# A change to a kernel

A Trainium2 kernel in raw Bass. Each change is traced through the code before it is run; then its result is given, and at the end why.

## The kernel

This version passes the check below. Parts that the changes do not touch are left out, as marked.

~~~python
from contextlib import ExitStack
import concourse.bass as bass
from concourse import mybir
F32 = mybir.dt.float32
F32R = mybir.dt.float32r
F16 = mybir.dt.float16
I32 = mybir.dt.int32
ALU = mybir.AluOpType
ACT = mybir.ActivationFunctionType
AX = mybir.AxisListType
P = 128
EPS = 1e-5
TO_INTEGER = 1.5 * 2.0 ** 23
def gnn_layer(nc, x, src, dst, etype, ew, W_self, b_self, W_rel, b_rel, ln1_g, ln1_b, ln2_g, ln2_b,
              W1, b1, W2, b2, out):
    N, D = x.shape
    E = src.shape[0]
    R = W_rel.shape[0]
    F = W1.shape[1]
    KD = D // P
    KF = F // P
    NT = 5
    TN = N // NT
    TP = TN + TN % 2
# ... lines 25 to 50 stand in the diff
    STAGES = 3
    WRING = 3
    RING = 2
    FG = [(0, 3 * TP), (3 * TP, 2 * TP)]
    UB = 6
    WARM = 28
    SUM_ROWS = [0, 32, 64]
    BK = SUM_ROWS[-1] + TR
    base = nc.sbuf_base + (-nc.sbuf_base) % 64
    def sb(name, shape, dt, kb):
        return nc.alloc_sbuf_tensor_at(name, shape, dt, offset=base + int(kb * 1024))
    T_hi = sb("T_hi", [P, R, NT, D], F32R, 0)
# ... lines 63 to 66 left out
    AT = [[sb("AT0_hi", [P, TR, TN], F32R, 132), sb("AT0_lo", [P, TR, TN], F32R, 142)],
          [sb("AT1_hi", [P, TR, TN], F32R, 112), sb("AT1_lo", [P, TR, TN], F32R, 122)]]
    x1 = sb("x1", [P, NT, D], F32, 152)
# ... lines 70 to 103 stand in the diff
    W1_hi = sb("W1_hi", [P, KD, F], F32R, 168)
    W1_lo = sb("W1_lo", [P, KD, F], F32R, 112)
    W2_hi = sb("W2_hi", [P, KF, D], F32R, 64)
# ... lines 107 to 117 left out
    mv = small[:, 30:40].rearrange("p (c s) -> p c s", s=2)
    rstd = small[:, 40:45]
    nmr = small[:, 45:50]
# ... lines 121 to 128 stand in the diff
    mv1 = small[:, 140:150].rearrange("p (c s) -> p c s", s=2)
    ve1 = small[:, 150:155]
    rs1 = small[:, 155:160]
    st2 = small[:, 100:112].rearrange("p (c s) -> p c s", s=6)
    mv2 = small[:, 112:116].rearrange("p (c s) -> p c s", s=2)
    ve2 = small[:, 116:118]
# ... lines 135 to 145 stand in the diff
    with ctx:
# ... lines 147 to 153 stand in the diff
        stage_in = [sem(f"stage_in{i}") for i in range(STAGES)]
# ... lines 155 to 157 left out
        iotas = sem("iotas")
        blk_iotas = sem("blk_iotas")
# ... lines 160 to 162 left out
        wmax_in = sem("wmax_in")
# ... lines 164 to 176 stand in the diff
        xstat = sem("xstat")
# ... lines 178 to 185 left out
        hT_b = sem("hT_b")
# ... lines 187 to 190 left out
        T_b = sem("T_b")
# ... lines 192 to 199 stand in the diff
        gen_in = sem("gen_in")
        gen_used = sem("gen_used")
# ... lines 202 to 261 left out
        def block_used(engine, b):
            n, i = b // HB, b % HB
            if i in LAST:
                engine.wait_ge(A_ps, group_of(n, LAST.index(i)))
            else:
                engine.wait_ge(blk_used, (HB - NG) * n + i - len([j for j in LAST if j < i]) + 1)
# ... lines 268 to 271 left out
        def h_bank(c):
            return ps[:, NT + c % 2, :]
# ... lines 274 to 282 stand in the diff
            return ps[:, [2, 3, 4][c % 3], :]
        @block.sync
        def _(sp):
            def load_x(c):
                for p0, p1 in SPANS:
                    sp.dma_start(x1[p0:p1, c, :], x[c * TN + p0:c * TN + p1, :]).then_inc(x_in[c], 16)
# ... lines 289 to 292 left out
            def sums_by_relation(c):
                sp.wait_ge(A_a, group_of(c, NG - 1))
                sp.wait_ge(A_b, group_of(c, NG - 1))
                if c >= 2:
                    sp.wait_ge(agg_ps, c - 1)
                for row, half in zip(SUM_ROWS, (0, 1, 0)):
                    sp.dma_start(f32(sums[row:row + TR, c % 2, :]),
                                 f32(AT[c % 2][half][SUMS:SUMS + 1, :, :])).then_inc(sums_in[c % 2], 16)
            load_x(0)
            load_x(1)
# ... lines 303 to 308 stand in the diff
                row = vec.rearrange("(a d) -> a d", a=1)
                sp.dma_start(buf[:, :], row.broadcast_to([P, D])).then_inc(consts_in, 16)
            with nc.allow_non_contiguous_dma("bias by partition"):
# ... lines 312 to 319 stand in the diff
            for u in range(U_REL, U_REL + STAGES):
# ... lines 321 to 329 left out
            for buf, vec in ((g2_bc, ln2_g), (b2_bc, ln2_b), (bf2_bc, b2)):
                row = vec.rearrange("(a d) -> a d", a=1)
# ... lines 332 to 336 left out
            for i in range(2):
                sp.wait_ge(out_done[i], ROWS_IN * len(range(i, NT, 2)))
        @block.gpsimd
        def _(pool):
            chain = [0]
            def link(ins):
                chain[0] += 1
# ... lines 344 to 351 stand in the diff
            g.memset(ones[:, :], 1.0).then_inc(blk_iotas, 1)
# ... lines 353 to 362 stand in the diff
            pool.wait_ge(xstat, 1)
# ... lines 364 to 377 stand in the diff
                pool.wait_ge(ln1_s, c + 1)
                g.tensor_tensor(rs1[0:TN, c:c + 1], ve1[0:TN, c:c + 1], mhalf[0:TN, 0:1], ALU.pow).then_inc(ln1_r, 1)
            for c in range(NT):
                b = c % 2
                pool.wait_ge(ln2_v, c + 1)
                link(g.tensor_scalar(ve2[0:TN, b:b + 1], mv2[0:TN, b, 1:2], EPS, None, ALU.add))
                g.tensor_tensor(rs2[0:TN, b:b + 1], ve2[0:TN, b:b + 1], mhalf[0:TN, 0:1], ALU.pow).then_inc(ln2_r, 1)
# ... lines 385 to 394 stand in the diff
                    unit_read(act, u - WRING)
# ... lines 396 to 399 left out
                a.copy(units[u][1], stage_view(u)).then_inc(w_hi, 1)
# ... lines 401 to 410 left out
            def A_high(n, g):
# ... lines 412 to 418 left out
                a.copy(AT[n % 2][0][:, :, i0 * BW:(i0 + nb) * BW].rearrange("p q (i d) -> p i q d", i=nb),
                       A_banks(g)[:, :, 0:TR * BW].rearrange("p i (q d) -> p i q d", q=TR)).then_inc(A_a, 1)
            def turn_act(c):
                act.wait_ge(xT_ps, c + 1)
                a.copy(x1T_hi[:, :, c, 0:TN],
# ... lines 424 to 431 stand in the diff
            h_of(1)
# ... lines 433 to 437 left out
            hT_high(2)
# ... lines 439 to 452 stand in the diff
                if 5 + 2 * r < U_REL:
# ... lines 454 to 493 left out
        def _(dve):
            v = nc.vector
            chain = [0]
            def link(ins):
                chain[0] += 1
                ins.then_inc(dchain, 1)
                dve.wait_ge(dchain, chain[0])
# ... lines 501 to 509 stand in the diff
            def row_means(c0, c1):
                for c in range(c0, c1):
                    i = v.bn_aggr(mv[0:TN, c, :], stats[0:TN, c, :])
                i.then_inc(xstat, 1)
            def x_nmr(c0, c1):
                v.scalar_tensor_tensor(out=nmr[:, c0:c1], in0=mv[:, c0:c1, 0], scalar=-1.0, in1=rstd[:, c0:c1],
                                       op0=ALU.mult, op1=ALU.mult).then_inc(xnmr, 1)
            def hT_low(c):
                dve.wait_ge(hT_a, c + 1)
                v.tensor_tensor(hT_all[:, :, 1, :, c, :],
# ... lines 520 to 540 stand in the diff
            row_stats(3)
# ... lines 542 to 555 stand in the diff
            link(v.reciprocal(scale, pow2))
# ... lines 557 to 649 stand in the diff
# ... lines 650 to 652 left out
                hi, lo = AT[n % 2]
# ... lines 654 to 682 left out
            def ln1_apply(c):
                row = x1[0:TN, c, :]
# ... lines 685 to 689 left out
                v.scalar_tensor_tensor(out=row, in0=row, scalar=rs1[0:TN, c:c + 1], in1=b1_bc[0:TN, :],
                                       op0=ALU.mult, op1=ALU.add).then_inc(x1_in, 1)
            def turn_low(c):
                dve.wait_ge(xT_a, c + 1)
                v.tensor_tensor(x1T_lo[:, :, c, 0:TN],
                                TURN.rearrange("p (k m) -> p k m", k=KD)[:, :, 0:TN],
                                f32(x1T_hi[:, :, c, 0:TN]), ALU.subtract).then_inc(xT_b, 1)
# ... lines 697 to 746 stand in the diff
# ... lines 747 to 756 left out
# ... lines 757 to 763 stand in the diff
# ... lines 764 to 771 left out
                for t in range(NT):
# ... lines 773 to 779 stand in the diff
                block(12)
                block(13)
# ... lines 782 to 788 stand in the diff
# ... lines 789 to 792 left out
# ... lines 793 to 799 stand in the diff
# ... lines 800 to 809 left out
# ... lines 810 to 815 stand in the diff
# ... lines 816 to 871 left out
        def _(pe):
            def mm(o, l, r, start, stop=False):
                return nc.tensor.matmul(o, l, r, start=start, stop=stop, skip_group_check=True)
# ... lines 875 to 882 left out
            def unit_product(u, s):
                half, w = u % 2, wring[:, u % WRING, :, :, :]
# ... lines 885 to 893 left out
                for k in range(2):
                    hi, lo = hT_all[:, half, 0, k, s, :], hT_all[:, half, 1, k, s, :]
# ... lines 896 to 899 left out
            def build(b):
                i = b % HB
                if i in GROUPS[0]:
                    if b >= HB:
                        pe.wait_ge(A_b, group_of(b // HB - 1, NG - 1))
                else:
                    pe.wait_ge(A_b, group_of(b // HB, 0))
# ... lines 907 to 937 stand in the diff
# ... lines 938 to 944 left out
            def aggregate_hi(c, pairs):
                o = agg_bank(c)[0:TN]
                for q in pairs:
                    r, s = q // NT, q % NT
                    if q == 0:
                        pe.wait_ge(A_a, group_of(c, NG - 1))
                        if c >= 2:
# ... lines 952 to 958 stand in the diff
                o = agg_bank(c)[0:TN]
                for q in pairs:
# ... lines 961 to 967 stand in the diff
# ... lines 968 to 973 left out
                mm(DEG[0:TN, 0:2], w, sum_ones[0:BK, :], True, True).then_inc(deg_ps, 1)
            def cols_of(t, k, c0, n):
                return t[:, k, :, :].rearrange("p c m -> p (c m)")[:, c0:c0 + n]
# ... lines 977 to 988 stand in the diff
# ... lines 989 to 995 left out
# ... lines 996 to 1011 stand in the diff
            def relation_half(u):
# ... lines 1013 to 1016 left out
# ... lines 1017 to 1032 stand in the diff
                    if not general_path:
                        build(b)
# ... lines 1035 to 1080 left out
            for g in range(len(FG)):
                c0, n = FG[g]
                if g == 1:
                    pe.wait_ge(xT_b, NT)
                for f in range(KF):
# ... lines 1086 to 1098 left out
                    for k in range(KD):
                        last = mm(o, W1_lo[:, k, f * P:(f + 1) * P], cols_of(x1T_hi, k, c0, n), False, k == KD - 1)
# ... lines 1101 to 1103 left out
            for c in range(NT):
# ... lines 1105 to 1110 left out
                for f in range(KF):
# ... lines 1112 to 1114 left out
                    last = mm(o, uh, W2_lo[:, f, :], False, f == KF - 1)
# ... lines 1116 to 1134 left out
~~~

## The check

Each version is built for the chip and then run in the instruction-level simulator with its race detector on. The run must end, and the outputs must be finite and agree with the reference within bounds. A version can fail by a data race, a semaphore race, a deadlock, NaN or inf, wrong values, a read of memory that it has not written, or a refusal by the build. The simulator fills memory that was never written with NaN and refuses most reads of bytes that still belong to an earlier tile.

## Change 1, to the kernel above

~~~diff
--- before.py
+++ after.py
@@ -25,26 +25,29 @@
     TR = NT * R
     SPANS = [(0, TN - TN % 16), (TN - TN % 16, TN)]
     ROWS_IN = 16 * len(SPANS)
-    EK = TN
-    ET = E // EK
-    EG = 3
-    EP = ET // EG
+    EC = E // TN
+    ES = 33
+    EG = EC // ES
+    EK = P
+    EW = ES * (EG - 1) + EK
+    assert EC * TN == E and EG * ES == EC
     BW = 25
     HB = TN // BW
     NB = NT * HB
-    SL = 8
+    SW = 2
+    SL = -(-BW // SW)
+    NS = NB * SL
+    SLOT_COLS = [(SW * j, min(BW, SW * (j + 1))) for j in range(SL)]
     GROUPS = [[0, 1, 2], [3, 4]]
     NG = len(GROUPS)
     LG = max(len(blocks) for blocks in GROUPS)
-    RATE, LAG, LEAD = 3.75, 6.0, 6.0
-    WINDOW = [(max(0, -int((LAG - RATE * j) // 1)), min(BW, int((RATE * j + LEAD) // 1) + 1)) for j in range(SL)]
-    WD = max(hi - lo for lo, hi in WINDOW)
-    WD += WD % 2
-    W0 = [min(lo, BW - WD) for lo, _ in WINDOW]
-    R_STEP, KEY0 = 93, 34
-    T_STEP = 3 * EK
-    assert R_STEP * R <= T_STEP and T_STEP * NT <= 2048 and KEY0 + BW < R_STEP
-    assert EK * ET == E and EG * EP == ET and TN * NT == N and BW * HB == TN and TR * BW <= 512
+    ROW0 = R * N // 2
+    K_STEP = SW + 2
+    G_STEP = BW + 2
+    FAR = 2000
+    NF = 4
+    assert ROW0 <= 1250 and G_STEP * TR <= 2048 and NS <= 512
+    assert TN * NT == N and BW * HB == TN and TR * BW <= 512 and SW % 2 == 0
     SUMS = TN + 1
     OW = SUMS
     UC = 1024
@@ -70,34 +73,36 @@
     bself_bc = sb("bself_bc", [P, D], F32, 162)
     g1_bc = sb("g1_bc", [P, D], F32, 164)
     b1_bc = sb("b1_bc", [P, D], F32, 166)
-    wp = sb("wp", [P, RING, 2, SL, P], F16, 168)
-    keq = sb("keq", [P, RING, SL, TR, WD], F16, 176)
-    iota_win = sb("iota_win", [P, SL, TR, WD], F16, 184.75)
-    eqp = sb("eqp", [P, SL, P], F16, 189.25)
-    fields = sb("fields", [P, 5, ET + SL], F32, 191.25)
-    slot = sb("slot", [P, 4, SL, 2], F16, 194.75)
+    eqp = sb("eqp", [P, RING, SL, P], F16, 168)
+    kw = sb("kw", [P, RING, 2, SL, TR, SW], F16, 174.5)
+    keq = sb("keq", [P, SL, TR, SW], F16, 178.75)
+    pairs = sb("pairs", [P, NF, NS, 2], F16, 180)
+    gfields = sb("gfields", [P, 5, EC], F32, 185.25)
+    iota_gen = sb("iota_gen", [P, TR, BW], F16, 188.5)
+    iota_q = sb("iota_q", [P, TR, SW], F16, 189.5)
+    gkeys = sb("gkeys", [P, TR, BW], F16, 189.75)
+    ghot = sb("ghot", [P, P], F16, 190.75)
+    gw = sb("gw", [P, 2, P], F16, 191)
     brel = sb("brel", [P, D], F32R, 200)
     ident = sb("ident", [P, P], F32, 202.5)
     ones = sb("ones", [P, P], F32, 203)
     small = sb("small", [P, 192], F32, 203.5)
-    key_off = sb("key_off", [P, NB, 4], F32, 204.25)
-    f_i32 = sb("f_i32", [P, NB + 8], I32, 204.75)
+    f_i32 = sb("f_i32", [P, 8], I32, 204.25)
     iota_p = sb("iota_p", [P, P], F16, 205)
     zeros = sb("zeros", [P, 64], F16, 205.25)
     sum_ones = sb("sum_ones", [P, 2], F32R, 205.40625)
     sums = sb("sums", [P, 2, TN], F32R, 205.5)
-    raw = sb("raw", [EP, 4, EG * EK], I32, 60)
-    TF = sb("TF", [EP, 5, EG * EK], F32, 66)
-    w16 = sb("w16", [EP, EG * EK], F16, 73.5)
-    iota_blk = sb("iota_blk", [P, NB], F32, 74.25)
-    ind = sb("ind", [EP, EG, NB], F32, 74.5)
-    ov = sb("ov", [EP, EG, NB], F32, 75)
-    uu = sb("uu", [EP, EG, NB], F32, 75.5)
-    from_min = sb("from_min", [EP, EG, NB], F32, 76)
-    from_max = sb("from_max", [EP, EG, NB], F32, 76.5)
-    away = sb("away", [EP, EG, NB], F32, 77)
-    miss = sb("miss", [EP, 5, EG, NB], F32, 77.5)
-    fcol = sb("fcol", [P, NB], F32, 79)
+    raw = sb("raw", [P, NF, EW], I32, 60)
+    DF = sb("DF", [P, NF, EW + EW % 2], F16, 64.25)
+    ahead = sb("ahead", [P, EG + 1, NS], F16, 66.5)
+    chosen = sb("chosen", [P, EG, NS], F16, 70.5)
+    slot_d = sb("slot_d", [P, NS], F16, 73.75)
+    Qt = sb("Qt", [P, NS], F32, 74.5)
+    drt = sb("drt", [P, NS], F32, 76)
+    inside = sb("inside", [P, NS], F32, 77.5)
+    wid = sb("wid", [P, NS], F16, 79)
+    step_tmp = sb("step_tmp", [P, EW], F32, 56)
+    order = sb("order", [P, EC], F32, 57.25)
     brel_raw = sb("brel_raw", [P, D], F32, 58)
     x1T_hi = sb("x1T_hi", [P, KD, NT, TP], F32R, 80)
     x1T_lo = sb("x1T_lo", [P, KD, NT, TP], F32R, 90)
@@ -121,8 +126,7 @@
     mhalf = small[:, 50:55]
     var_e = small[:, 55:60]
     rdeg = small[:, 60:65]
-    dmin = small[0:EP, 65:65 + EG]
-    dmax = small[0:EP, 68:68 + EG]
+    edge_d = small[0:TN, 65:65 + EG + 1]
     bf1 = small[:, 76:76 + KF]
     st1 = small[:, 84:90]
     nm1 = small[:, 94:95]
@@ -135,11 +139,11 @@
     rs2 = small[:, 118:120]
     gslot = small[:, 124:129]
     gkey = small[:, 129:130]
-    negt = small[0:EP, 132:132 + EG]
-    vsum = small[0:EP, 135:136]
-    wmax = small[0:EP, 136:137]
+    vsum = small[:, 132:134]
+    wmax = small[0:TN, 136:137]
     pow2 = small[:, 137:138]
     scale = small[:, 138:139]
+    vdiff = small[:, 160:161]
     ps = nc.alloc_psum_tensor("ps", [P, 8, 512], F32)
     hT_all = hT[:, :, 0:4 * NT * TN].rearrange("p h (a k c m) -> p h a k c m", a=2, k=2, c=NT)
     ctx = ExitStack()
@@ -147,7 +151,9 @@
         def sem(name):
             return ctx.enter_context(nc.semaphore(name))
         dst_in = sem("dst_in")
-        edges_in = sem("edges_in")
+        w_in = sem("w_in")
+        src_in = sem("src_in")
+        tails = sem("tails")
         x_in = [sem(f"x_in{c}") for c in range(NT)]
         consts_in = sem("consts_in")
         brel_in = sem("brel_in")
@@ -164,13 +170,13 @@
         wsum_ps = sem("wsum_ps")
         scale_in = sem("scale_in")
         w_high_in = sem("w_high_in")
-        efields = sem("efields")
         dsts = sem("dsts")
-        eT = sem("eT")
-        find = sem("find")
-        fcnt = sem("fcnt")
-        first_in = sem("first_in")
-        turned = sem("turned")
+        srcs = sem("srcs")
+        w_low_in = sem("w_low_in")
+        choice = sem("choice")
+        picked = sem("picked")
+        keyed = sem("keyed")
+        w_pairs = sem("w_pairs")
         viol = sem("viol")
         vcnt = sem("vcnt")
         regs_in = sem("regs_in")
@@ -192,8 +198,8 @@
         brel_hi = sem("brel_hi")
         brel_lo = sem("brel_lo")
         xpad = sem("xpad")
-        picked = sem("picked")
         eq_in = sem("eq_in")
+        key_in = sem("key_in")
         blk_in = sem("blk_in")
         blk_used = sem("blk_used")
         gen_m = sem("gen_m")
@@ -274,9 +280,11 @@
         def agg_bank(c):
             return ps[:, c % 2, :]
         DEG, TURN = ps[:, 2, :], ps[:, 3, :]
-        FIRSTS, WSUM = ps[:, 7, 0:NB], ps[:, 7, 64:65]
-        FIELDS = [ps[0:EK, 7, 0:3 * ET], ps[0:EK, 6, 0:2 * ET]]
-        COUNT = ps[:, 7, 504:505]
+        WSUM = ps[:, 7, 511:512]
+        COUNT = ps[:, 7, 504:506]
+        F_ps, D_ps, WH_ps = ps[0:EK, NT, 0:NS], ps[0:EK, NT + 1, 0:NS], ps[0:EK, NT + 2, 0:NS]
+        LH = (NS + 1) // 2
+        WL_ps = [ps[0:EK, NT, NS:NS + LH], ps[0:EK, NT + 1, NS:NS + NS - LH]]
         def U_bank(i):
             return ps[:, [4, 5, 6, 7, 1, 0][i % UB], :]
         def ybank(c):
@@ -303,6 +311,10 @@
             load(0)
             for c in range(2, NT):
                 load_x(c)
+            for f, vec in ((0, src), (2, etype)):
+                flat = vec.rearrange("(p e) -> p e", p=TN)
+                sp.dma_start(raw[0:TN, f, 0:EC], flat).then_inc(src_in, 16)
+                sp.dma_start(raw[0:TN - 1, f, EC:EW], flat[1:TN, 0:EW - EC]).then_inc(src_in, 16)
             load(1)
             load(2)
             for buf, vec in ((bself_bc, b_self), (g1_bc, ln1_g), (b1_bc, ln1_b)):
@@ -312,8 +324,9 @@
                 sp.dma_start(bf1, b1.rearrange("(f p) -> p f", p=P)).then_inc(consts_in, 16)
             sp.wait_ge(blk_iotas, 1)
             for row in SUM_ROWS:
-                for t in range(NT):
-                    sp.dma_start(brel_raw[row + t * R:row + (t + 1) * R, :], b_rel).then_inc(brel_in, 16)
+                for r in range(R):
+                    sp.dma_start(brel_raw[row + r * NT:row + (r + 1) * NT, :],
+                                 b_rel[r:r + 1, :].broadcast_to([NT, D])).then_inc(brel_in, 16)
             for u in range(STAGES, U_REL):
                 load(u)
             sums_by_relation(0)
@@ -344,8 +357,9 @@
                 ins.then_inc(pchain, 1)
                 pool.wait_ge(pchain, chain[0])
             g = nc.gpsimd
-            g.iota(iota_blk[:, :], [[BW, NB]], base=0, channel_multiplier=0, allow_small_or_imprecise_dtypes=True)
-            g.iota(negt, [[-1, EG]], base=0, channel_multiplier=-EG, allow_small_or_imprecise_dtypes=True)
+            g.memset(raw[:, 1, EC:EW], FAR)
+            g.memset(raw[:, 0, EC:EW], 0)
+            g.memset(raw[:, 2:4, EC:EW], 0).then_inc(tails, 1)
             g.memset(mhalf, -0.5)
             g.memset(f32(sums[:, :, :]), 0.0)
             g.memset(brel_raw[:, :], 0.0)
@@ -353,10 +367,11 @@
             link(g.memset(ident[:, :], 0.0))
             g.affine_select(out=ident[:, :], in_=ident[:, :], compare_op=ALU.not_equal, fill=1.0, base=0,
                             pattern=[[-1, P]], channel_multiplier=1).then_inc(blk_iotas, 1)
-            link(g.memset(key_off[:, :, :], 0.0))
-            g.iota(key_off[:, :, 1], [[BW, NB]], base=-KEY0, channel_multiplier=0,
-                   allow_small_or_imprecise_dtypes=True)
-            g.iota(iota_p[:, :], [[1, P]], base=0, channel_multiplier=0, allow_small_or_imprecise_dtypes=True)
+            g.iota(slot_d[:, :], [[BW, NB], [SW, SL]], base=0, channel_multiplier=0,
+                   allow_small_or_imprecise_dtypes=True).then_inc(iotas, 1)
+            g.iota(iota_p[:, :], [[1, P]], base=-ROW0, channel_multiplier=0, allow_small_or_imprecise_dtypes=True)
+            link(g.memset(wid[:, :], float(SW)))
+            g.memset(wid[:, :].rearrange("p (b j) -> p b j", j=SL)[:, :, SL - 1:SL], float(SLOT_COLS[-1][1] - SLOT_COLS[-1][0]))
             def x_rstd(c0, c1):
                 link(g.tensor_scalar(var_e[:, c0:c1], mv[:, c0:c1, 1], EPS, None, ALU.add))
                 g.tensor_tensor(rstd[:, c0:c1], var_e[:, c0:c1], mhalf[:, c0:c1], ALU.pow).then_inc(xrstd, 1)
@@ -364,14 +379,15 @@
             x_rstd(0, 2)
             pool.wait_ge(xstat, 2)
             x_rstd(2, NT)
-            link(g.memset(eqp[:, :, OW:P], 0.0))
-            g.memset(eqp[:, :, SUMS:SUMS + 1], 1.0)
+            link(g.memset(eqp[:, :, :, OW:P], 0.0))
+            g.memset(eqp[:, :, :, SUMS:SUMS + 1], 1.0)
+            link(g.memset(ghot[:, :], 0.0))
+            g.memset(ghot[:, SUMS:SUMS + 1], 1.0)
             g.memset(zeros[:, :], 0.0)
-            for j in range(SL):
-                i = g.iota(iota_win[:, j, :, :].rearrange("p (t r) d -> p t r d", t=NT),
-                           [[T_STEP, NT], [R_STEP, R], [1, WD]], base=W0[j] + KEY0, channel_multiplier=0,
-                           allow_small_or_imprecise_dtypes=True)
-            i.then_inc(iotas, 1)
+            g.iota(iota_gen[:, :, :], [[G_STEP, TR], [1, BW]], base=0, channel_multiplier=0,
+                   allow_small_or_imprecise_dtypes=True)
+            g.iota(iota_q[:, :, :], [[K_STEP, TR], [1, SW]], base=0, channel_multiplier=0,
+                   allow_small_or_imprecise_dtypes=True).then_inc(iotas, 1)
             for c in range(NT):
                 pool.wait_ge(ln1_v, c + 1)
                 g.tensor_scalar(ve1[0:TN, c:c + 1], mv1[0:TN, c, 1:2], EPS, None, ALU.add).then_inc(ln1_s, 1)
@@ -385,10 +401,11 @@
         @block.scalar
         def _(act):
             a = nc.scalar
-            act.dma_start(raw[:, 1, :], dst.rearrange("(p e) -> p e", p=EP)).then_inc(dst_in, 16)
-            act.dma_start(raw[:, 3, :], ew.bitcast(I32).rearrange("(p e) -> p e", p=EP)).then_inc(edges_in, 16)
-            act.dma_start(raw[:, 0, :], src.rearrange("(p e) -> p e", p=EP)).then_inc(edges_in, 16)
-            act.dma_start(raw[:, 2, :], etype.rearrange("(p e) -> p e", p=EP)).then_inc(edges_in, 16)
+            act.wait_ge(tails, 1)
+            for f, vec, signal in ((1, dst, dst_in), (3, ew.bitcast(I32), w_in)):
+                flat = vec.rearrange("(p e) -> p e", p=TN)
+                act.dma_start(raw[0:TN, f, 0:EC], flat).then_inc(signal, 16)
+                act.dma_start(raw[0:TN - 1, f, EC:EW], flat[1:TN, 0:EW - EC]).then_inc(signal, 16)
             def high_part(u):
                 act.wait_ge(stage_in[u % STAGES], 16 * (u // STAGES + 1))
                 if WRING <= u < U_REL:
@@ -424,8 +441,8 @@
                        TURN.rearrange("p (k m) -> p k m", k=KD)[:, :, 0:TN]).then_inc(xT_a, 1)
             act.wait_ge(blk_iotas, 1)
             a.activation(nm1, ones[:, 0:1], ACT.Relu).then_inc(table_in, 1)
-            act.wait_ge(dst_in, 16)
-            a.copy(TF[:, 4, :], raw[:, 1, :]).then_inc(dsts, 1)
+            act.wait_ge(dst_in, 16 * 2)
+            a.copy(DF[0:TN, 1, 0:EW], raw[0:TN, 1, :]).then_inc(dsts, 1)
             high_part(0)
             act.wait_ge(xnmr, 1)
             h_of(0)
@@ -439,14 +456,18 @@
             h_of(4)
             hT_high(3)
             act.wait_ge(scale_in, 1)
-            a.mul(w16[:, :], raw[:, 3, :].bitcast(F32), scale[0:EP]).then_inc(w_high_in, 1)
+            a.mul(DF[0:TN, 2, 0:EW], raw[0:TN, 3, :].bitcast(F32), scale[0:TN]).then_inc(w_high_in, 1)
             hT_high(4)
-            act.wait_ge(w_high_in, 1)
-            a.copy(TF[:, 2, :], w16[:, :]).then_inc(w_high_in, 1)
             high_part(1)
             high_part(2)
-            act.wait_ge(brel_in, 16 * len(SUM_ROWS) * NT)
+            act.wait_ge(brel_in, 16 * len(SUM_ROWS) * R)
             a.copy(brel[0:BK, :], brel_raw[0:BK, :]).then_inc(brel_hi, 1)
+            act.wait_ge(picked, 2)
+            a.copy(pairs[0:EK, 2, :, :], WH_ps.unsqueeze(2).broadcast_to([EK, NS, 2]))
+            for half, s0 in enumerate((0, LH)):
+                n = LH if half == 0 else NS - LH
+                i = a.copy(pairs[0:EK, 3, s0:s0 + n, :], WL_ps[half].unsqueeze(2).broadcast_to([EK, n, 2]))
+            i.then_inc(w_pairs, 1)
             high_part(3)
             high_part(4)
             for r in range(R):
@@ -501,9 +522,6 @@
             def low_part(u):
                 dve.wait_ge(w_hi, u + 1)
                 v.tensor_tensor(units[u][2], stage_view(u), f32(units[u][1]), ALU.subtract).then_inc(w_lo, 1)
-            def firsts(n):
-                return [dve.value_load(f_i32[0:1, HB * n + i:HB * n + i + 1], min_val=0, max_val=ET)
-                        for i in range(HB)]
             def row_stats(c):
                 dve.wait_ge(x_in[c], ROWS_IN)
                 return v.bn_stats(stats[0:TN, c, :], x1[0:TN, c, :])
@@ -520,21 +538,17 @@
                                 h_bank(c).rearrange("p (h k m) -> p h k m", h=2, k=2)[:, :, :, 0:TN],
                                 f32(hT_all[:, :, 0, :, c, :]), ALU.subtract).then_inc(hT_b, 1)
             link(v.memset(small[:, 0:45], 0.0))
-            v.memset(fields[:, :, ET:ET + SL], -5000.0)
             v.memset(f32(sum_ones[0:SUM_ROWS[2], :]), 1.0)
             v.memset(f32(sum_ones[SUM_ROWS[2]:P, :]), 0.0)
             i = row_stats(0)
-            dve.wait_ge(dst_in, 16)
-            dst_t = raw[:, 1, :].rearrange("p (g e) -> p g e", g=EG)
-            link(v.tensor_reduce(dmax, dst_t, AX.X, ALU.max))
-            dve.wait_ge(blk_iotas, 1)
-            blk3 = iota_blk[0:EP, :].unsqueeze(1).broadcast_to([EP, EG, NB])
-            dmax3 = dmax.unsqueeze(2).broadcast_to([EP, EG, NB])
-            v.tensor_tensor(ind[:, :, :], blk3, dmax3, ALU.is_gt).then_inc(find, 1)
+            dve.wait_ge(dst_in, 16 * 2)
+            link(v.tensor_copy(edge_d, raw[0:TN, 1, 0:ES * (EG + 1)].rearrange("p (j e) -> p j e", e=ES)[:, :, 0]))
+            link(v.memset(edge_d[0:1, 0:1], -1.0))
             link(row_stats(1))
             row_means(0, 2)
-            dve.wait_ge(edges_in, 16 * 3)
-            v.tensor_reduce(wmax, raw[:, 3, :].bitcast(F32), AX.X, ALU.max, apply_absolute_value=True).then_inc(wmax_in, 1)
+            dve.wait_ge(w_in, 16 * 2)
+            v.tensor_reduce(wmax, raw[0:TN, 3, 0:EC].bitcast(F32), AX.X, ALU.max,
+                            apply_absolute_value=True).then_inc(wmax_in, 1)
             row_stats(2)
             dve.wait_ge(xrstd, 1)
             x_nmr(0, 2)
@@ -542,14 +556,16 @@
             link(row_stats(4))
             row_means(2, NT)
             low_part(0)
-            link(v.tensor_scalar(TF[:, 1, :], raw[:, 0, :], 0.5 - EK / 2, 1.0 / EK, ALU.add, ALU.mult))
+            dve.wait_ge(iotas, 1)
+            for j in range(EG + 1):
+                i = v.tensor_scalar(ahead[0:TN, j, :], slot_d[0:TN, :], edge_d[:, j:j + 1], None, ALU.is_gt)
+            link(i)
             hT_low(0)
             dve.wait_ge(xrstd, 2)
             x_nmr(2, NT)
             hT_low(1)
-            link(v.tensor_scalar(TF[:, 1, :], TF[:, 1, :], TO_INTEGER, -TO_INTEGER, ALU.add, ALU.add))
-            v.scalar_tensor_tensor(out=TF[:, 0, :], in0=TF[:, 1, :], scalar=float(-EK), in1=raw[:, 0, :],
-                                   op0=ALU.mult, op1=ALU.add)
+            v.tensor_tensor(chosen[0:TN, :, :], ahead[0:TN, 0:EG, :], ahead[0:TN, 1:EG + 1, :],
+                            ALU.subtract).then_inc(choice, 1)
             dve.wait_ge(wsum_ps, 1)
             link(v.tensor_scalar(pow2.bitcast(I32), WSUM.bitcast(I32), 0x7F800000, None, ALU.bitwise_and))
             link(v.tensor_scalar(pow2, pow2, 2.0 ** -100, 2.0 ** 100, ALU.max, ALU.min))
@@ -557,93 +573,82 @@
             link(v.tensor_scalar(scale, scale, 2.0 ** 14, None, ALU.mult))
             v.tensor_scalar(scale.bitcast(I32), scale.bitcast(I32), 0x7F800000, None, ALU.bitwise_and).then_inc(scale_in, 1)
             hT_low(2)
-            dve.wait_ge(fcnt, 1)
-            v.tensor_copy(f_i32[:, 0:NB], FIRSTS).then_inc(first_in, 1)
-            v.tensor_copy(fcol[:, :], FIRSTS).then_inc(first_in, 1)
+            dve.wait_ge(src_in, 16 * 4)
+            link(v.tensor_scalar(step_tmp[0:TN, :], raw[0:TN, 2, :], -R / 2, float(N), ALU.add, ALU.mult))
+            v.tensor_tensor(DF[0:TN, 0, 0:EW], step_tmp[0:TN, :], raw[0:TN, 0, :], ALU.add).then_inc(srcs, 1)
             hT_low(3)
-            link(v.scalar_tensor_tensor(out=TF[:, 1, :], in0=TF[:, 1, :], scalar=float(T_STEP),
-                                        in1=raw[:, 1, :], op0=ALU.mult, op1=ALU.add))
-            v.scalar_tensor_tensor(out=TF[:, 1, :], in0=raw[:, 2, :], scalar=float(R_STEP), in1=TF[:, 1, :],
-                                   op0=ALU.mult, op1=ALU.add)
             hT_low(4)
-            dve.wait_ge(w_high_in, 2)
+            dve.wait_ge(w_high_in, 1)
             dve.wait_ge(scale_in, 1)
-            v.scalar_tensor_tensor(out=TF[:, 3, :], in0=raw[:, 3, :].bitcast(F32), scalar=scale[0:EP],
-                                   in1=TF[:, 2, :], op0=ALU.mult, op1=ALU.subtract).then_inc(efields, 1)
+            v.scalar_tensor_tensor(out=DF[0:TN, 3, 0:EW], in0=raw[0:TN, 3, :].bitcast(F32), scalar=scale[0:TN],
+                                   in1=DF[0:TN, 2, 0:EW], op0=ALU.mult, op1=ALU.subtract).then_inc(w_low_in, 1)
             low_part(1)
-            dve.wait_ge(first_in, 1)
-            r = firsts(0)
-            link(v.tensor_reduce(dmin, dst_t, AX.X, ALU.min))
-            v.tensor_tensor(from_max[:, :, :], blk3, dmax3, ALU.subtract)
-            link(v.tensor_tensor(from_min[:, :, :], blk3, dmin.unsqueeze(2).broadcast_to([EP, EG, NB]), ALU.subtract))
-            v.scalar_tensor_tensor(out=ov[:, :, :], in0=from_min[:, :, :], scalar=float(-BW), in1=ind[:, :, :],
-                                   op0=ALU.is_gt, op1=ALU.is_gt)
-            link(v.tensor_scalar(away[:, :, :], from_max[:, :, :], float(KEY0 - R_STEP) + 0.5, None, ALU.is_lt))
-            link(v.scalar_tensor_tensor(out=away[:, :, :], in0=from_min[:, :, :], scalar=KEY0 + 0.5,
-                                        in1=away[:, :, :], op0=ALU.is_gt, op1=ALU.max))
-            v.tensor_scalar(from_max[:, :, :], from_max[:, :, :], float(1 - BW), None, ALU.max)
-            v.tensor_scalar(from_min[:, :, :], from_min[:, :, :], 0.0, None, ALU.min)
-            dve.wait_ge(eT, 1)
-            for f0, f1 in ((0, 3), (3, 5)):
-                i = v.tensor_copy(
-                    fields[0:EK, f0:f1, 0:ET].rearrange("e f (p g) -> e f g p", g=EG),
-                    FIELDS[f0 // 3].rearrange("e (f g p) -> e f g p", f=f1 - f0, g=EG))
-                i.then_inc(turned, 1)
-            def build(b, r):
+            link(v.tensor_tensor(order[0:TN, :], raw[0:TN, 1, 0:EC], raw[0:TN, 1, 1:EC + 1], ALU.is_gt))
+            v.memset(vsum, 0.0)
+            link(v.tensor_reduce(vsum[0:TN, 1:2], order[0:TN, :], AX.X, ALU.add))
+            def by_two(ap):
+                return ap.unsqueeze(2).broadcast_to([EK, NS, 2])
+            dve.wait_ge(picked, 1)
+            link(v.tensor_scalar(Qt[0:EK, :], F_ps, ROW0 - (TN - 1) / 2, 1.0 / TN, ALU.add, ALU.mult))
+            link(v.tensor_scalar(Qt[0:EK, :], Qt[0:EK, :], TO_INTEGER, -TO_INTEGER, ALU.add, ALU.add))
+            link(v.tensor_tensor(drt[0:EK, :], D_ps, slot_d[0:EK, :], ALU.subtract))
+            v.scalar_tensor_tensor(out=pairs[0:EK, 0, :, :], in0=by_two(Qt[0:EK, :]), scalar=float(-TN),
+                                   in1=by_two(F_ps), op0=ALU.mult, op1=ALU.add)
+            link(v.tensor_scalar(drt[0:EK, :], drt[0:EK, :], -1.0, float(SW), ALU.max, ALU.min))
+            v.scalar_tensor_tensor(out=pairs[0:EK, 1, :, :], in0=by_two(Qt[0:EK, :]), scalar=float(K_STEP),
+                                   in1=by_two(drt[0:EK, :]), op0=ALU.mult, op1=ALU.add).then_inc(keyed, 1)
+            def build(b):
+                at, z = slice(SL * b, SL * (b + 1)), b % RING
+                if b >= RING:
+                    block_used(dve, b - RING)
+                v.tensor_tensor(eqp[0:EK, z, :, 0:OW].rearrange("e s (n z) -> e s n z", z=2),
+                                iota_p[0:EK, 0:OW].rearrange("e (n z) -> e n z", z=2).unsqueeze(1)
+                                .broadcast_to([EK, SL, OW // 2, 2]),
+                                pairs[0:EK, 0, at, :].unsqueeze(2).broadcast_to([EK, SL, OW // 2, 2]),
+                                ALU.is_equal).then_inc(eq_in, 1)
                 if b >= 1:
                     dve.wait_ge(blk_in, b)
-                v.tensor_tensor(slot[0:EK, :, :, :],
-                                fields[0:EK, 0:4, bass.ds(r, SL)].unsqueeze(3).broadcast_to([EK, 4, SL, 2]),
-                                key_off[0:EK, b, :].unsqueeze(2).unsqueeze(3).broadcast_to([EK, 4, SL, 2]),
-                                ALU.subtract).then_inc(picked, 1)
-                def spread(i, n):
-                    return slot[0:EK, i, :, :].unsqueeze(2).broadcast_to([EK, SL, n, 2])
-                def by_pairs(ap):
-                    return ap.rearrange("e s (n z) -> e s n z", z=2)
-                dve.wait_ge(picked, b + 1)
-                v.tensor_tensor(by_pairs(eqp[0:EK, :, 0:OW]),
-                                iota_p[0:EK, 0:OW].rearrange("e (n z) -> e n z", z=2).unsqueeze(1)
-                                .broadcast_to([EK, SL, OW // 2, 2]),
-                                spread(0, OW // 2), ALU.is_equal).then_inc(eq_in, 1)
-                if b >= RING:
-                    block_used(dve, b - RING)
-                v.tensor_tensor(by_pairs(keq[0:EK, b % RING, :, :, :].rearrange("e s q d -> e s (q d)")),
-                                by_pairs(iota_win[0:EK, :, :, :].rearrange("e s q d -> e s (q d)")),
-                                spread(1, TR * WD // 2), ALU.is_equal)
-                dve.wait_ge(eq_in, b + 1)
+                v.tensor_tensor(keq[0:EK, :, :, :], iota_q[0:EK, :, :].unsqueeze(1).broadcast_to([EK, SL, TR, SW]),
+                                pairs[0:EK, 1, at, :].unsqueeze(2).broadcast_to([EK, SL, TR, SW]),
+                                ALU.is_equal).then_inc(key_in, 1)
+                dve.wait_ge(key_in, b + 1)
                 for part in range(2):
-                    i = v.tensor_tensor(by_pairs(wp[0:EK, b % RING, part, :, :]), by_pairs(eqp[0:EK, :, :]),
-                                        spread(2 + part, P // 2), ALU.mult)
+                    i = v.tensor_tensor(kw[0:EK, z, part, :, :, :], keq[0:EK, :, :, :],
+                                        pairs[0:EK, 2 + part, at, :].unsqueeze(2).broadcast_to([EK, SL, TR, SW]),
+                                        ALU.mult)
                 i.then_inc(blk_in, 1)
-            def gen_keys():
-                return keq[:, 0, :, :, :].rearrange("p s q d -> p (s q d)")[:, 0:TR * BW].rearrange(
-                    "p (q d) -> p q d", q=TR)
+            def general_fields():
+                link(v.tensor_copy(gfields[0:TN, 0, :], DF[0:TN, 0, 0:EC]))
+                link(v.tensor_scalar(gfields[0:TN, 1, :], gfields[0:TN, 0, :], ROW0 - (TN - 1) / 2, 1.0 / TN,
+                                     ALU.add, ALU.mult))
+                link(v.tensor_scalar(gfields[0:TN, 1, :], gfields[0:TN, 1, :], TO_INTEGER, -TO_INTEGER,
+                                     ALU.add, ALU.add))
+                link(v.scalar_tensor_tensor(out=gfields[0:TN, 0, :], in0=gfields[0:TN, 1, :], scalar=float(-TN),
+                                            in1=gfields[0:TN, 0, :], op0=ALU.mult, op1=ALU.add))
+                link(v.tensor_scalar(gfields[0:TN, 1, :], gfields[0:TN, 1, :], float(G_STEP), None, ALU.mult))
+                v.tensor_copy(gfields[0:TN, 2:4, :], DF[0:TN, 2:4, 0:EC])
+                link(v.tensor_copy(gfields[0:TN, 4, :], DF[0:TN, 1, 0:EC]))
             def general(n, g):
                 for i in GROUPS[g]:
                     b = HB * n + i
-                    with dve.Fori(0, ET) as t:
-                        v.tensor_copy(gslot[0:EK, :], fields[0:EK, :, bass.ds(t, 1)].squeeze(2)).then_inc(gen_m, 1)
-                        dve.wait_ge(gen_m, t * 5 + (b * ET * 5 + 1))
-                        v.tensor_scalar(gkey[0:EK], gslot[0:EK, 4:5], float(b * BW), -1.0,
+                    with dve.Fori(0, EC) as t:
+                        v.tensor_copy(gslot[0:TN, :], gfields[0:TN, :, bass.ds(t, 1)].squeeze(2)).then_inc(gen_m, 1)
+                        dve.wait_ge(gen_m, t * 5 + (b * EC * 5 + 1))
+                        v.tensor_scalar(gkey[0:TN], gslot[0:TN, 4:5], float(b * BW), -1.0,
                                         ALU.subtract, ALU.max).then_inc(gen_m, 1)
-                        dve.wait_ge(gen_m, t * 5 + (b * ET * 5 + 2))
-                        v.scalar_tensor_tensor(out=gkey[0:EK], in0=gkey[0:EK], scalar=float(BW),
-                                               in1=gslot[0:EK, 4:5], op0=ALU.min,
-                                               op1=ALU.subtract).then_inc(gen_m, 1)
-                        dve.wait_ge(gen_m, t * 5 + (b * ET * 5 + 3))
-                        v.scalar_tensor_tensor(out=gkey[0:EK], in0=gkey[0:EK], scalar=float(KEY0),
-                                               in1=gslot[0:EK, 1:2], op0=ALU.add, op1=ALU.add).then_inc(gen_m, 1)
-                        v.tensor_scalar(eqp[0:EK, 0, 0:OW], iota_p[0:EK, 0:OW], gslot[0:EK, 0:1], None,
+                        dve.wait_ge(gen_m, t * 5 + (b * EC * 5 + 2))
+                        v.tensor_scalar(gkey[0:TN], gkey[0:TN], float(BW), None, ALU.min).then_inc(gen_m, 1)
+                        dve.wait_ge(gen_m, t * 5 + (b * EC * 5 + 3))
+                        v.tensor_tensor(gkey[0:TN], gkey[0:TN], gslot[0:TN, 1:2], ALU.add).then_inc(gen_m, 1)
+                        v.tensor_scalar(ghot[0:TN, 0:OW], iota_p[0:TN, 0:OW], gslot[0:TN, 0:1], None,
                                         ALU.is_equal).then_inc(gen_m, 1)
-                        dve.wait_ge(gen_m, t * 5 + (b * ET * 5 + 5))
+                        dve.wait_ge(gen_m, t * 5 + (b * EC * 5 + 5))
                         for part in range(2):
-                            v.tensor_scalar(wp[0:EK, 0, part, 0, :], eqp[0:EK, 0, :],
-                                            gslot[0:EK, 2 + part:3 + part], None, ALU.mult)
-                        v.tensor_scalar(gen_keys()[0:EK, :, 0:WD], iota_win[0:EK, 0, :, :], gkey[0:EK], None,
-                                        ALU.is_equal)
-                        v.tensor_scalar(gen_keys()[0:EK, :, WD:BW], iota_win[0:EK, SL - 1, :, 2 * WD - BW:WD],
-                                        gkey[0:EK], None, ALU.is_equal).then_inc(gen_in, 1)
-                        dve.wait_ge(gen_used, t + (b * ET + 1))
+                            v.tensor_scalar(gw[0:TN, part, :], ghot[0:TN, :], gslot[0:TN, 2 + part:3 + part],
+                                            None, ALU.mult)
+                        v.tensor_scalar(gkeys[0:TN, :, :], iota_gen[0:TN, :, :], gkey[0:TN], None,
+                                        ALU.is_equal).then_inc(gen_in, 1)
+                        dve.wait_ge(gen_used, t + (b * EC + 1))
             def A_low(n, g):
                 dve.wait_ge(A_a, group_of(n, g))
                 if n == 1 and g == 0:
@@ -697,50 +702,33 @@
             low_part(2)
             self_add(0)
             self_add(1)
-            dve.wait_ge(iotas, 1)
-            dve.wait_ge(turned, 2)
-            build(0, r[0])
+            dve.wait_ge(iotas, 2)
+            dve.wait_ge(w_pairs, 1)
+            dve.wait_ge(keyed, 1)
+            build(0)
             for c in range(2, NT):
                 self_add(c)
             low_part(3)
-            dve.wait_ge(first_in, 2)
-            link(v.tensor_tensor(uu[:, :, :], fcol[0:EP, :].unsqueeze(1).broadcast_to([EP, EG, NB]),
-                                 negt.unsqueeze(2).broadcast_to([EP, EG, NB]), ALU.add))
-            v.scalar_tensor_tensor(out=miss[:, 0, :, :], in0=uu[:, :, :], scalar=0.5, in1=ov[:, :, :],
-                                   op0=ALU.is_gt, op1=ALU.mult)
-            v.scalar_tensor_tensor(out=miss[:, 1, :, :], in0=uu[:, :, :], scalar=0.5 - SL, in1=ov[:, :, :],
-                                   op0=ALU.is_lt, op1=ALU.mult)
-            v.scalar_tensor_tensor(out=from_max[:, :, :], in0=uu[:, :, :], scalar=float(RATE), in1=from_max[:, :, :],
-                                   op0=ALU.mult, op1=ALU.subtract)
-            v.scalar_tensor_tensor(out=from_min[:, :, :], in0=uu[:, :, :], scalar=float(-RATE),
-                                   in1=from_min[:, :, :], op0=ALU.mult, op1=ALU.add)
-            link(v.scalar_tensor_tensor(out=away[:, :, :], in0=uu[:, :, :], scalar=0.5, in1=away[:, :, :],
-                                        op0=ALU.is_lt, op1=ALU.mult))
-            v.scalar_tensor_tensor(out=miss[:, 2, :, :], in0=from_max[:, :, :], scalar=float(LEAD), in1=ov[:, :, :],
-                                   op0=ALU.is_gt, op1=ALU.mult)
-            v.scalar_tensor_tensor(out=miss[:, 3, :, :], in0=from_min[:, :, :], scalar=float(LAG), in1=ov[:, :, :],
-                                   op0=ALU.is_gt, op1=ALU.mult)
-            link(v.scalar_tensor_tensor(out=miss[:, 4, :, :], in0=uu[:, :, :], scalar=0.5 - SL, in1=away[:, :, :],
-                                        op0=ALU.is_gt, op1=ALU.mult))
-            v.tensor_reduce(vsum, miss[:, :, :, :].rearrange("p a g b -> p (a g b)"), AX.X, ALU.add).then_inc(viol, 1)
-            build(1, r[1])
+            link(v.tensor_tensor(inside[0:EK, :], drt[0:EK, :], wid[0:EK, :], ALU.is_lt))
+            link(v.scalar_tensor_tensor(out=inside[0:EK, :], in0=drt[0:EK, :], scalar=0.0, in1=inside[0:EK, :],
+                                        op0=ALU.is_ge, op1=ALU.mult))
+            v.tensor_reduce(vsum[0:EK, 0:1], inside[0:EK, :], AX.X, ALU.add).then_inc(viol, 1)
+            build(1)
             dve.wait_ge(vcnt, 1)
-            v.tensor_copy(f_i32[:, NB:NB + 1], COUNT).then_inc(regs_in, 1)
+            link(v.tensor_scalar(vdiff, COUNT[:, 0:1], -1.0, float(E), ALU.mult, ALU.add))
+            v.scalar_tensor_tensor(out=f_i32[:, 0:1], in0=vdiff, scalar=0.0, in1=COUNT[:, 1:2], op0=ALU.max,
+                                   op1=ALU.add).then_inc(regs_in, 1)
             low_part(4)
             dve.wait_ge(brel_hi, 1)
             v.tensor_tensor(brel[SUM_ROWS[2]:BK, :], brel_raw[SUM_ROWS[2]:BK, :], f32(brel[SUM_ROWS[2]:BK, :]),
                             ALU.subtract).then_inc(brel_lo, 1)
             dve.wait_ge(regs_in, 1)
-            flag = dve.value_load(f_i32[0:1, NB:NB + 1], min_val=0, max_val=1 << 20)
-            first = [r]
+            flag = dve.value_load(f_i32[0:1, 0:1], min_val=0, max_val=1 << 20)
             def stages(general_path):
-                def blocks_of(n):
-                    if not general_path:
-                        first[0] = firsts(n)
                 def block(b):
                     n, i = b // HB, b % HB
                     if not general_path:
-                        build(b, first[0][i])
+                        build(b)
                     elif i in LAST:
                         general(n, LAST.index(i))
                 for t in range(NT):
@@ -757,7 +745,6 @@
                 low_part(7)
                 self_bias(1)
                 self_bias(2)
-                blocks_of(1)
                 block(5)
                 low_part(8)
                 A_low(0, 1)
@@ -773,7 +760,6 @@
                     T_low(3, t)
                 A_low(1, 0)
                 block(9)
-                blocks_of(2)
                 block(10)
                 A_low(1, 1)
                 block(11)
@@ -782,7 +768,6 @@
                 ln1_sum(0)
                 A_low(2, 0)
                 block(14)
-                blocks_of(3)
                 block(15)
                 A_low(2, 1)
                 ln1_stats(0)
@@ -793,7 +778,6 @@
                 ln1_sum(1)
                 A_low(3, 0)
                 block(19)
-                blocks_of(4)
                 block(20)
                 A_low(3, 1)
                 ln1_stats(1)
@@ -810,6 +794,7 @@
             links = chain[0]
             with dve.If(flag > 0):
                 block_used(dve, 1)
+                general_fields()
                 stages(True)
             chain[0] = links
             with dve.Else():
@@ -907,31 +892,27 @@
                 pe.wait_ge(blk_in, b + 1)
                 o = A_bank(i)[:, 0:TR * BW].rearrange("p (q d) -> p q d", q=TR)
                 for j in range(SL):
-                    lo, hi = WINDOW[j]
-                    keys = keq[0:EK, b % RING, j, :, lo - W0[j]:hi - W0[j]]
+                    lo, hi = SLOT_COLS[j]
                     for part in range(2):
-                        last = mm(o[:, :, lo:hi], wp[0:EK, b % RING, part, j, :], keys, j == 0 and part == 0,
-                                  j == SL - 1 and part == 1)
+                        last = mm(o[:, :, lo:hi], eqp[0:EK, b % RING, j, :], kw[0:EK, b % RING, part, j, :, 0:hi - lo],
+                                  j == 0 and part == 0, j == SL - 1 and part == 1)
                 if i in LAST:
                     last.then_inc(A_ps, 1)
                 else:
                     last.then_inc(blk_used, 1)
-            def gen_keys():
-                return keq[:, 0, :, :, :].rearrange("p s q d -> p (s q d)")[:, 0:TR * BW].rearrange(
-                    "p (q d) -> p q d", q=TR)
             def general_tile(i, start):
                 o = A_bank(i)[:, 0:TR * BW].rearrange("p (q d) -> p q d", q=TR)
-                mm(o, wp[0:EK, 0, 0, 0, :], gen_keys()[0:EK], start)
-                return mm(o, wp[0:EK, 0, 1, 0, :], gen_keys()[0:EK], False)
+                mm(o, gw[0:TN, 0, :], gkeys[0:TN, :, :], start)
+                return mm(o, gw[0:TN, 1, :], gkeys[0:TN, :, :], False)
             def general(n, g):
                 if (n, g) == (0, 1) or n >= 1:
                     pe.wait_ge(A_b, group_of(n, g) - 1)
                 for i in GROUPS[g]:
                     b = HB * n + i
-                    pe.wait_ge(gen_in, b * ET + 1)
+                    pe.wait_ge(gen_in, b * EC + 1)
                     general_tile(i, True).then_inc(gen_used, 1)
-                    with pe.Fori(1, ET) as t:
-                        pe.wait_ge(gen_in, t + (b * ET + 1))
+                    with pe.Fori(1, EC) as t:
+                        pe.wait_ge(gen_in, t + (b * EC + 1))
                         general_tile(i, False).then_inc(gen_used, 1)
                 mm(A_bank(GROUPS[g][-1])[0:64, 0:2], zeros[:, :], zeros[:, 0:2], False, True).then_inc(A_ps, 1)
             def turn_x1(c):
@@ -952,7 +933,7 @@
                             pe.wait_ge(agg_ev, c - 1)
                     if c == 0 and s == 0:
                         pe.wait_ge(T_b, max(NT * (R - 1) + 2, NT * (r + 1)))
-                    w = AT[c % 2][0][0:TN, s * R + r, :]
+                    w = AT[c % 2][0][0:TN, q, :]
                     mm(o, w, T_hi[0:TN, r, s, :], q == 0)
                     mm(o, w, T_lo[0:TN, r, s, :], False)
             def aggregate_lo(c, pairs):
@@ -961,7 +942,7 @@
                     r, s = q // NT, q % NT
                     if q == 0:
                         pe.wait_ge(A_b, group_of(c, NG - 1))
-                    i = mm(o, AT[c % 2][1][0:TN, s * R + r, :], T_hi[0:TN, r, s, :], False, q == TR - 1)
+                    i = mm(o, AT[c % 2][1][0:TN, q, :], T_hi[0:TN, r, s, :], False, q == TR - 1)
                 return i
             def biases(c):
                 if c == 0:
@@ -977,12 +958,8 @@
             pe.wait_ge(blk_iotas, 1)
             for _ in range(WARM):
                 mm(ps[:, 0, 0:P], ones[:, :], ones[:, :], True, True)
-            pe.wait_ge(find, 1)
-            for g in range(EG):
-                i = mm(FIRSTS, ones[0:EP, :], ind[:, g, :], g == 0, g == EG - 1)
-            i.then_inc(fcnt, 1)
             pe.wait_ge(wmax_in, 1)
-            mm(WSUM, ones[0:EP, :], wmax, True, True).then_inc(wsum_ps, 1)
+            mm(WSUM, ones[0:TN, :], wmax, True, True).then_inc(wsum_ps, 1)
             pe.wait_ge(blk_iotas, 2)
             turn_h(0)
             turn_h(1)
@@ -996,16 +973,20 @@
             unit_product(0, 4).then_inc(unit_done, 1)
             unit_product(1, 0).then_inc(self_ps, 1)
             unit_product(1, 1).then_inc(self_ps, 1)
+            def pick(o, f, s0, s1):
+                for g in range(EG):
+                    i = mm(o, DF[0:TN, f, ES * g:ES * g + EK], chosen[0:TN, g, s0:s1], g == 0, g == EG - 1)
+                return i
+            pe.wait_ge(hT_b, NT)
+            pe.wait_ge(choice, 1)
             pe.wait_ge(dsts, 1)
-            pe.wait_ge(efields, 1)
-            pe.wait_ge(first_in, 2)
-            pe.wait_ge(hT_b, NT - 1)
-            for f in range(5):
-                for g in range(EG):
-                    c0 = (f % 3) * ET + g * EP
-                    i = nc.tensor.transpose(FIELDS[f // 3][:, c0:c0 + EP], TF[:, f, g * EK:(g + 1) * EK],
-                                            ident[0:EP, 0:EP])
-            i.then_inc(eT, 1)
+            pe.wait_ge(srcs, 1)
+            pick(F_ps, 0, 0, NS)
+            pick(D_ps, 1, 0, NS).then_inc(picked, 1)
+            pe.wait_ge(w_low_in, 1)
+            pick(WH_ps, 2, 0, NS)
+            pick(WL_ps[0], 3, 0, LH)
+            pick(WL_ps[1], 3, LH, NS).then_inc(picked, 1)
             unit_product(1, 2).then_inc(self_ps, 1)
             unit_product(1, 3).then_inc(self_ps, 1)
             unit_product(1, 4).then_inc(self_ps, 1)
@@ -1017,16 +998,16 @@
                 if u % 2 == 0:
                     i.then_inc(unit_done, 1)
             relation_half(2)
-            pe.wait_ge(hT_b, NT)
-            pe.wait_ge(turned, 2)
+            pe.wait_ge(keyed, 1)
+            pe.wait_ge(w_pairs, 1)
             build(0)
             pe.wait_ge(viol, 1)
-            mm(COUNT, ones[0:EP, :], vsum, True, True).then_inc(vcnt, 1)
+            mm(COUNT, ones[:, :], vsum, True, True).then_inc(vcnt, 1)
             relation_half(3)
             build(1)
             relation_half(4)
             pe.wait_ge(regs_in, 1)
-            flag = pe.value_load(f_i32[0:1, NB:NB + 1], min_val=0, max_val=1 << 20)
+            flag = pe.value_load(f_i32[0:1, 0:1], min_val=0, max_val=1 << 20)
             def stages(general_path):
                 def block(b):
                     n, i = b // HB, b % HB
~~~

### Trace

**Step 1. The hunks in order.**
- Constants: EK becomes 128, with EC, ES=33, EG, EW, SW=2, SL, NS, ROW0 and key steps. WINDOW is gone.
- SBUF map: new `eqp`, `kw`, `keq`, `pairs`, `gfields`, `raw`, `DF`, `ahead`, `chosen`, `slot_d` and others.
- `small` columns: `edge_d`, `vsum`, `wmax`, `vdiff`.
- Semaphores: `w_in`, `src_in`, `tails`, `srcs`, `w_low_in`, `choice`, `keyed`, `w_pairs`, `key_in`. `efields`, `eT`, `find`, `fcnt`, `first_in` and `turned` are removed.
- PSUM: `F_ps` bank 5, `D_ps` bank 6, `WH_ps` bank 7, `WL_ps` in the rest of banks 5 and 6. COUNT is two columns, WSUM is column 511.
- SP: src and etype loads move here. `brel_raw` rows are ordered by relation.
- Pool: memsets of the `raw` tails, new iotas, `wid`, `ghot`.
- ACT: dst and ew loads behind `tails`, casts into `DF`, copies into `pairs`.
- DVE: `chosen`, key arithmetic, new `build`, general path, order check.
- PE: `pick` matmuls replace transposes. `build` and `general_tile` get new operands. A is indexed by q.

**Step 2. Sizes.** `GROUPS` covers five blocks, so HB=5, TN=125, N=625. ROW0<=1250 admits R=4, giving TR=20. SL=ceil(25/2)=13 and NS=25*13=325. E is not printed. Old `FIELDS` needed 3*ET<=512 and EC is a multiple of 33; EC=165, EG=5, EW=132+128=260 is the largest choice.

With those numbers:
- `raw` 4*260*4=4160 B in 4352.
- `DF` 2080 B in 2304.
- `ahead` 6*650=3900 B in 4096.
- `chosen` 3250 B in 3328.
- `pairs` 5200 B in 5376.
- `eqp` 2*13*128*2=6656 B, ending exactly at 174.5.
- `kw` 4160 B in 4352.
- `gfields` 3300 B in 3328.

Nothing overlaps its neighbour among the printed new buffers. `WL_ps[0]` ends at column 325+163=488, inside the bank.

**Step 3. Who writes the tails of `raw`, and in what order?** Pool starts with
`g.memset(raw[:, 1, EC:EW], FAR)`, `g.memset(raw[:, 0, EC:EW], 0)` and `g.memset(raw[:, 2:4, EC:EW], 0).then_inc(tails, 1)`.
They cover all 128 partitions, columns 165 to 260. ACT starts with `act.wait_ge(tails, 1)` and then writes `raw[0:TN - 1, f, EC:EW]` for f=1 and f=3. The increment is on the last memset. Each Q7 core takes its share of instructions in order and completion needs all eight cores, so the earlier memsets are done as well. Fields 1 and 3 are ordered.

**Step 4. Fields 0 and 2.** SP executes `load_x(0)`, `load_x(1)`, `load(0)`, `load_x(2..4)` and then
`sp.dma_start(raw[0:TN - 1, f, EC:EW], flat[1:TN, 0:EW - EC]).then_inc(src_in, 16)`
for f=0 and f=2. Is there a wait on `tails` before it? The only wait on that name in the diff is ACT's. The name is new, so no unchanged hidden line can hold it. `load_x` is printed and only starts DMAs. The body of `load` is left out, but it cannot name `tails`. SP's `sp.wait_ge(blk_iotas, 1)`, which would follow the Pool memsets, stands after these DMAs and after the constants.

For f=0 the DMA writes partitions 0 to 123, columns 165 to 260. The memset writes the same bytes with zeros. They sit on separate queues, and the Trainium skill's overview says engines run independently and synchronise only through semaphores. This is a write against a write that nothing printed orders. f=2 meets the third memset in the same way. In practice the memset is probably finished first, so the values may be right, but a race detector needs an ordering edge, not a likely time.

**Step 5. Does a later wait rescue this?** DVE waits `src_in` 64, which orders the consumer after the DMAs only. Nothing sends an edge from the memset to the start of the SP DMA. The pair stays open.

**Step 6. Banks of the picks.** PE does `pick(F_ps, 0, 0, NS)` and `pick(D_ps, 1, 0, NS).then_inc(picked, 1)`, then `pe.wait_ge(w_low_in, 1)`, then `WH_ps`, then `pick(WL_ps[0], 3, 0, LH)` into bank 5 and `WL_ps[1]` into bank 6. DVE increments `w_low_in` before `low_part(1)` and before `dve.wait_ge(picked, 1)`. After that wait it reads `F_ps` in bank 5, reads `D_ps` in bank 6, and reads `F_ps` again in the pairs instruction. `keyed` is incremented only at the end, and PE waits for it much later.

So PE may write bank 5 columns 325 to 487 while DVE reads bank 5 columns 0 to 324, same quadrants. The Trainium skill's PSUM page warns that disjoint columns of one bank and quadrant still collide. This is a second unordered pair. The five WH matmuls in between give time, not an order.

**Step 7. Contents of `pairs` on ACT.** ACT waits `picked` 2 and reads banks 7, 5 and 6. DVE may read bank 5 or 6 in that time, since `keyed` is not waited. That is another bank overlap of the kind in step 6, here ACT against DVE.

**Step 8. `vsum`.** `v.memset(vsum, 0.0)` is followed by `tensor_reduce(vsum[0:TN, 1:2], ...)` with no link between. Both write on the same DVE queue. The start of the later one after a pipeline drain keeps the writes in order, though no semaphore stands there. It adds nothing firmer than step 4.

**Step 9. Operand legality.** The new DVE instructions have at most one PSUM tensor each: `D_ps` with `slot_d`, `F_ps` with `Qt`, COUNT with `vdiff`. Pool touches SBUF only. The new matmuls pair F16 with F16 or F32 with F32. COUNT is [128,2] from `vsum` [128,2], whose upper rows the memset fills. No refusal is seen.

**Step 10. Progress and values.** `tails` 1, `dst_in` 32, `w_in` 32, `src_in` 64, `picked` 2, `iotas` 2 and `key_in` b+1 all match their increments. `brel_in` 16*3*R matches R DMAs per row group. Source index: (type-R/2)*625+src is at most 1249 in size and exact in F16. Bias row order r*NT+t matches the q ordering. The `build` matmuls read columns `0:hi-lo`, 2 or 1 wide, inside SW. No cycle of waits appears.

**Step 11. Weighing.** The SP DMA into `raw` tails against the Pool memset is met first and exists on every schedule, as no edge is present. The PSUM bank overlap of steps 6 and 7 follows and is the same kind. Both would be reported as data races, so the forecast is a data race, with the SP loads the likeliest report.

Verdict before the run: it fails with a data race (chance of passing: 6 in 100).

### Result

The version failed with a data race.

~~~text
RaceCondition: Single-core race (core 0)
WRITE(raw_83) without proper synchronization with prior op WRITE(raw_83) which is Pool instruction #6, but this WRITE is only synchronized with Pool instructions through #4. The current op is SDMA packets on HWDGE queue of SP (qSPDynamicHW) engines 0,1,2,3 (#12 on engine 0).
Prior Instruction I-239 :  PL Memset out=[dt.int32@raw_83_set+165:[[1040, 128], [1, 95]]] mode=Const constant=0 
Current Instruction I-125 :  SP DMACopy out=[dt.int32@raw_83_set+165:[[1040, 124], [1, 95]]] in=[dt.int32@in_src_set+165:[[165, 124], [1, 95]]] queue=qSPDynamicHW mode=Copy oob_is_err=True cce_op=AluOpType.bypass single_packet=False ant_dge_precooked=True  update:S[src_in]+=16
~~~

## Trying a fix

Step 4 found it: the prior write, Pool #6, is the zero memset of `raw` field 0; SP's `in_src` DMA, ordered only through Pool #4, overwrites 124 rows of 95 columns. `tails` must gate SP. Steps 6 to 8 name further unordered pairs, mended too with `keyed` and a `vsum` link.

~~~diff
--- before.py
+++ after.py
@@ -312,4 +312,5 @@
             for c in range(2, NT):
                 load_x(c)
+            sp.wait_ge(tails, 1)
             for f, vec in ((0, src), (2, etype)):
                 flat = vec.rearrange("(p e) -> p e", p=TN)
@@ -585,5 +586,5 @@
             low_part(1)
             link(v.tensor_tensor(order[0:TN, :], raw[0:TN, 1, 0:EC], raw[0:TN, 1, 1:EC + 1], ALU.is_gt))
-            v.memset(vsum, 0.0)
+            link(v.memset(vsum, 0.0))
             link(v.tensor_reduce(vsum[0:TN, 1:2], order[0:TN, :], AX.X, ALU.add))
             def by_two(ap):
@@ -986,4 +987,5 @@
             pe.wait_ge(w_low_in, 1)
             pick(WH_ps, 2, 0, NS)
+            pe.wait_ge(keyed, 1)
             pick(WL_ps[0], 3, 0, LH)
             pick(WL_ps[1], 3, LH, NS).then_inc(picked, 1)
~~~

`tails` rises with Pool's third memset, after both that touch fields 0 and 2, and Pool waits on nothing before it. The `keyed` wait keeps the low weight picks off banks 5 and 6 while DVE reads them; DVE needs only `picked` 1 and ACT's early work there, so no cycle appears. The link orders both `vsum` writes. The remaining risk is a reused buffer or bank whose other users are left out; a pass is likelier than not. Chance of passing: 77 in 100.

The patched version passed the check.

The pass confirms that `sp.wait_ge(tails, 1)` cures the reported race; the patched version was not run on a chip. No run tested the `keyed` wait or the `vsum` link alone, so neither is proven needed. "Steps 6 to 8 name further unordered pairs" is false for step 8, which calls its pair ordered. The `keyed` wait gives up the overlap of the `WL_ps` picks with DVE's key arithmetic. Moving the `blk_iotas` wait ahead of the loads would also order them.

## Why change 1 failed

The rule is the one quoted in step 4: engines run independently and only semaphores order them. ACT's wait on `tails` therefore gives no order by itself to SP's DMAs. The kernel before the change filled `raw` by DMA alone and had no tail memset to meet. A chip is exposed too: a memset landing last would zero shifted `src` values. No chip run shows it.

The trace in hindsight. The trace's forecast was right, and step 4 decided it with the exact pair, f=0.

Step 8 is false in its reason: "The start of the later one after a pipeline drain keeps the writes in order". The Trainium skill's VectorE page says that an op which is not held starts earlier, and that DRAIN is no visibility fence. The first result does not name this pair, and the patched version links it.

Step 10 is false in "at most 1249 in size". With R=4 the minimum is -2*625+0 = -1250, so the size reaches 1250, still exact in F16.

Steps 6 and 7 named overlaps in banks 5 and 6. The runs neither confirm nor refute them as something the check reports. By the code, the patched version closes both: PE writes `WL_ps` only after `keyed`, and ACT reads only after those picks.

R=4 and EC=165 in step 2 were inferred; the message's strides 1040 and 165 confirm EW and EC.

To carry over. When a buffer gains a memset of its tail and several queues then load over it, check that each issuing engine's first overlapping DMA is ordered after the memset, for instance by a wait on the memset's semaphore or on one that is raised by a later compute instruction of the memset's engine, not by a trailing nop. A wait on one of the engines does not serve the others unless a further semaphore passes the order on.
